# A change to a kernel

A Trainium2 kernel in raw Bass. Each change is traced through the code before it is run; then its result is given, and at the end why.

## The inputs

From the reference program:

~~~python
kernel_name = 'mk_conv_preact_d4_conv_nchw64_r2_d1e8b8'
~~~

The reference program's inputs, by name, type and shape:

~~~text
x: float32 [32, 32, 32, 32]
L0_conv_Wg: float32 [32, 8]
L0_conv_bg: float32 [8]
L0_conv_Wexp: float32 [8, 32, 32, 3, 3]
L0_conv_bexp: float32 [8, 32]
L1_conv_w_route: float32 [4, 32]
L1_conv_b_route: float32 [4]
L1_conv_w_experts: float32 [4, 32, 32, 3, 3]
L2_conv_codebook: float32 [512, 32]
L3_conv_w_grid: float32 [18, 32]
L3_conv_b_grid: float32 [18]
L3_conv_w_conv: float32 [32, 32, 3, 3]
~~~

## The kernel

This version passes the check below. Parts that the changes do not touch are left out, as marked.

~~~python
from contextlib import ExitStack
import numpy as np
import concourse.bass as bass
from concourse import mybir
ALU = mybir.AluOpType
ACT = mybir.ActivationFunctionType
AX = mybir.AxisListType
F32 = mybir.dt.float32
U32 = mybir.dt.uint32
BF16 = mybir.dt.bfloat16
F16 = mybir.dt.float16
B, C, H, W = 32, 32, 32, 32
PIX = H * W
IMG = 4
GROUPS = B // IMG
P = IMG * C
PS = 8
NV = H // PS + 1
PATCHES = NV * NV
WIN = PS + 2
G0 = NV * PS + 2
WROW = WIN * WIN
CUT = PS * WIN
E0 = 8
ROWN = NV * PS * PS
E1 = 4
G1 = W + 2
TAPS = 9
BLK = 4
NBLK = W // BLK
XB = 4
KC = NBLK // XB
XW = BLK + 1
SET = IMG
THIRDS = 3
DENSE = TAPS // THIRDS
TURNED = 2
NEAR = TURNED * DENSE
CORNERS = 4
FETCHED = 5
LEAD = 3
FILLS = 2 * CORNERS
TENTS = 3
SPREADS = 4
SHIFT = 21
STEP = 5
PARTED = [0, 1, 2, 3, 5]
ZR = IMG * TAPS
FW = W + 1
CODES = 512
CCH = CODES // 128
TILES = PIX // 128
CHUNKS = TILES
TC = TAPS * C
PARTK = TC // 3
EPS = 1e-5
EXPERT = 3 * C * 3 * C
PIECES = 4
PICK = EXPERT // PIECES
ITEMS = PATCHES * IMG
SLICES = 3
XS = IMG * NV * CUT
SLICE = XS + IMG * NV * 3 * C
RAW = SLICE + PIX // 128 * IMG * CORNERS * C
KEPT = 4
XS1 = 2560
SLICED = 16 * (3 * IMG + 1)
GROUP_TILES = 32
WHOLE = float(3 << 22)
FAR = 35.0
MIDDLE = FAR * (NBLK - 1) / 2 + (H + 1) / 2
PARTS = 3
INPUTS = ["x", "Wg", "bg", "Wexp", "bexp", "w_route", "b_route", "w_mix", "codebook", "codebook_t",
          "w_grid", "b_grid", "w_conv", "ident", "gate_of", "ones",
          "code_at", "first_rank", "grid", "row_at", "column_at", "image_at"]
def build(nc, A):
    ctx = ExitStack()
    with ctx:
        def sb(name, shape, dt=F32):
            return ctx.enter_context(nc.sbuf_tensor(name, shape, dt))
        def bank(name):
            return ctx.enter_context(nc.psum_tensor(name, [128, 512], F32))
        def sem(name):
            return ctx.enter_context(nc.semaphore(name))
        ident = sb("ident_sb", [128, 128])
        spread = sb("spread", [2 * E0, 2, C])
        ones = sb("ones_sb", [128, 128])
        code_at = sb("code_at_sb", [128, CCH])
        rank = sb("rank_sb", [ITEMS, E0])
        grid = sb("grid_sb", [128, 2, TILES * TAPS])
        wg = sb("wg_sb", [C, E0])
        bg = sb("bg_sb", [ITEMS, E0])
        wmix = sb("wmix", [3 * C, E1, 3 * C])
        wroute = sb("wroute", [128, IMG, E1])
        broute = sb("broute", [128, E1])
        cb2 = sb("cb2", [128, CODES])
        negone = sb("negone", [C, 1])
        codes_b = sb("codes_b", [128, PARTS, CCH * C], BF16)
        wgrid = sb("wgrid", [128, IMG * 2 * TAPS])
        bgrid = sb("bgrid", [128, 2 * TAPS])
        wc = sb("wc", [PARTK, 3, C])
        row_at = sb("row_at_sb", [128, KC])
        column_at = sb("column_at_sb", [128, XW])
        image_at = sb("image_at_sb", [128, IMG])
        kept = sb("kept", [128, KEPT, PIX])
        stats = sb("stats", [128, 2, 6])
        mv = sb("mv", [128, 2])
        ve = sb("ve", [128, 1])
        sd = sb("sd", [128, 1])
        nr = sb("nr", [128, 4])
        xp0 = sb("xp0", [128, G0 * G0])
        arena = sb("arena", [128, RAW + IMG * KC * XW * C])
        slice0 = sb("slice0", [128, SLICE])
        slices = [slice0[:], arena[:, 0:SLICE], arena[:, SLICE:2 * SLICE]]
        xs0 = [a[0:3 * C, 0:XS].rearrange("p (i n s) -> p i n s", i=IMG, s=CUT) for a in slices]
        w0 = [a[0:3 * C, XS:].rearrange("p (n i d o) -> p n i d o", i=IMG, d=3, o=C) for a in slices]
        win = arena[:, 0:PATCHES * WROW].rearrange("p (n s) -> p n s", s=WROW)
        flat = arena[:, 0:CHUNKS * 128].rearrange("p (n c) -> p n c", c=128)
        zrow = arena[0:96, CHUNKS * 128:CHUNKS * 128 + TURNED * 128].rearrange("p (m n) -> p m n", m=TURNED)
        quads = arena[:, SLICE:RAW].rearrange("p (n i k c) -> p n i k c", i=IMG, k=CORNERS, c=C)
        raw = arena[:, RAW:].rearrange("p (k x n) -> p k x n", k=KC, x=XW)
        wsum = sb("wsum", [128, PATCHES])
        feat = sb("feat", [ITEMS, C])
        feat_t = sb("feat_t", [C, ITEMS])
        lg = sb("lg", [ITEMS, 6, E0])
        mx = sb("mx", [ITEMS, 4])
        expert = sb("expert", [ITEMS, PIECES], U32)
        rt_t = sb("rt_t", [2 * E0, PATCHES, IMG])
        gb = sb("gb", [128, 2, PATCHES])
        yc_sb = sb("yc", [128, NV * ROWN])
        yc = yc_sb[:]
        yb = arena[:, SLICE:SLICE + NV * ROWN]
        xp1 = sb("xp1", [128, G1 * G1])
        sm1 = sb("sm1", [128, 4, IMG, E1])
        mix = sb("mix", [3 * C, IMG, 3 * C])
        xn2 = sb("xn2", [128, PIX + W + 1])
        xs2 = sb("xs2", [128, 2, 128])
        onehot = sb("onehot", [128, CCH, CODES], BF16)
        diag = sb("diag", [128, IMG, 128], F16)
        spelt = sb("spelt", [128, IMG * 128], F16)
        ident_h = sb("ident_h", [128, 128], F16)
        ones_h = sb("ones_h", [128, 128], F16)
        top = sb("top", [128, IMG, 8])
        code = sb("code", [128, IMG, 8], U32)
        code_f = sb("code_f", [128, 2, IMG])
        q2 = arena[:, SLICE + NV * ROWN:SLICE + NV * ROWN + PIX]
        pos = sb("pos", [128, 2, IMG, TILES * TAPS])
        near = sb("near", [128, 2, IMG, TILES, NEAR, XW])
        block_sb = sb("block", [128, G0 * NV])
        block = block_sb[:, 0:IMG * TILES * NEAR].rearrange("p (n d) -> p n d", d=NEAR)
        rowsum = block_sb[:].rearrange("p (h v) -> p h v", h=G0)
        z = sb("z", [128, TILES, IMG, NEAR])
        zs = sb("zs", [128, SPREADS, NEAR * 128])
        whole = sb("whole", [128, 2, IMG * TILES * DENSE])
        cell = sb("cell", [128, IMG * TILES * DENSE])
        part = sb("part", [128, 2, 2, IMG * TILES * DENSE])
        index = sb("index", [128, 2, IMG * TILES * DENSE], U32)
        shares = sb("shares", [128, 2, IMG * TILES * DENSE, 2, 2])
        fetched = sb("fetched", [128, FETCHED, DENSE, CORNERS * C])
        codes = zs[:, 0, 0:CCH * C]
        tent = sb("tent", [128, TENTS, KC, NEAR, 128])
        xs1 = arena[0:3 * C, XS1:XS1 + IMG * H * G1].rearrange("p (i n) -> p i n", i=IMG)
        tent_flat = tent[:].rearrange("p u c d n -> p (u c d n)")
        first_picked = [arena[0:ITEMS, XS1:XS1 + PICK], arena[0:ITEMS, XS1 + PICK:XS1 + 2 * PICK],
                        tent_flat[0:ITEMS, 0:PICK], tent_flat[0:ITEMS, PICK:2 * PICK]]
        picked = [arena[0:ITEMS, PICK * (h % 2):PICK * (h % 2 + 1)] for h in range(PIECES)]
        picture = sb("picture", [128, 2, IMG, KC, XW * C])
        strip = sb("strip", [128, 2, TURNED, DENSE * XW, C])
        samp = sb("samp", [128, 2, TC])
        samp_t = sb("samp_t", [PARTK, SET, 3, 128])
        fin = sb("fin", [128, PIX])
        cbsq = fin[0:C, 0:CODES]
        codes_rest = fin[:, CODES:CODES + CCH * C]
        P0, P1, P2, P3, P4, P5, P6, PT = [bank(f"bank{n}") for n in range(8)]
        PO = PT[:, 384:512]
        PP = [P0, P1, P2, P3, P4]
        STRIPS = [P3, P5, P6]
        SCORES = [P0, P1]
        CELLS = [P2, P4]
        w_dram = nc.dram_tensor("picked_weights", [ITEMS, PIECES, PICK], F32).ap()
        win_dram = nc.dram_tensor("windows", [IMG, C * PATCHES, WROW], F32).ap()
        sum_dram = nc.dram_tensor("window_means", [IMG, C * PATCHES], F32).ap()
        y_dram = nc.dram_tensor("y_patches", [IMG, C * PATCHES, PS * PS], F32).ap()
        flat_dram = [nc.dram_tensor(f"flat_{h}", [H * FW, IMG * C], F32).ap() for h in range(2)]
        z_dram = [nc.dram_tensor(f"z_rows_{h}", [TILES * IMG, NEAR * 128], F32).ap() for h in range(2)]
        quad_dram = [nc.dram_tensor(f"quads_{h}", [PIX * IMG, CORNERS * C], F32).ap() for h in range(2)]
        loaded = sem("loaded")
        loaded_later = sem("loaded_later")
        zeroed = sem("zeroed")
        sq_ready = sem("sq_ready")
        norms_ready = sem("norms_ready")
        x_loaded = [sem(f"x_loaded{n}") for n in range(KEPT)]
        var_ready = sem("var_ready")
        sd_ready = sem("sd_ready")
        win_ready = sem("win_ready")
        win_out = [sem(f"win_out{i}") for i in range(IMG)]
        sliced = [sem(f"sliced{n}") for n in range(SLICES)]
        expert_ready = sem("expert_ready")
        w_picked = [sem(f"w_picked{h}") for h in range(PIECES)]
        w_out = [sem(f"w_out{h}") for h in range(PIECES)]
        wsum_ready = sem("wsum_ready")
        wsum_out = sem("wsum_out")
        feat_loaded = sem("feat_loaded")
        feat_turned = sem("feat_turned")
        feat_sb = sem("feat_sb")
        logit_ready = sem("logit_ready")
        diff_ready = sem("diff_ready")
        exp_ready = sem("exp_ready")
        route_ready = sem("route_ready")
        route_t = sem("route_t")
        route_t_sb = sem("route_t_sb")
        gate_done = sem("gate_done")
        gate_ready = sem("gate_ready")
        conv0_done = sem("conv0_done")
        conv0_read = sem("conv0_read")
        yc_done = sem("yc_done")
        y_out = [sem(f"y_out{i}") for i in range(IMG)]
        y_in = sem("y_in")
        pooled = sem("pooled")
        xn1_ready = sem("xn1_ready")
        stacked = [sem(f"stacked{n}") for n in range(2)]
        rlog_ready = sem("rlog_ready")
        z_ready = sem("z_ready")
        ez_ready = sem("ez_ready")
        bd_ready = sem("bd_ready")
        conv1_done = sem("conv1_done")
        x2_ready = sem("x2_ready")
        xn2_ready = sem("xn2_ready")
        staged2 = sem("staged2")
        score_done = sem("score_done")
        score_read = sem("score_read")
        code_ready = sem("code_ready")
        diag_ready = sem("diag_ready")
        spelt_done = sem("spelt_done")
        spelt_sb = sem("spelt_sb")
        onehot_ready = sem("onehot_ready")
        q_done = sem("q_done")
        q_read = sem("q_read")
        xn3_ready = sem("xn3_ready")
        off_done = sem("off_done")
        cells_t = sem("cells_t")
        cells_sb = sem("cells_sb")
        flat_sb = sem("flat_sb")
        flat_out = [sem(f"flat_out{r}") for r in range(4)]
        pads_out = sem("pads_out")
        quads_out = sem("quads_out")
        index_ready = sem("index_ready")
        gathered = [sem(f"gathered{u}") for u in range(FETCHED)]
        rows_ready = sem("rows_ready")
        columns_ready = sem("columns_ready")
        away_ready = sem("away_ready")
        part_ready = sem("part_ready")
        part_sb = sem("part_sb")
        near_ready = sem("near_ready")
        xn0_ready = sem("xn0_ready")
        rows_turned = sem("rows_turned")
        rows_sb = sem("rows_sb")
        rows_out = sem("rows_out")
        spread_in = [sem(f"spread_in{u}") for u in range(SPREADS)]
        picture_loaded = [sem(f"picture_loaded{q}") for q in range(XB)]
        strip_read = sem("strip_read")
        picture_ready = sem("picture_ready")
        tent_ready = sem("tent_ready")
        strip_done = sem("strip_done")
        samp_ready = sem("samp_ready")
        summing = sem("summing")
        summed = sem("summed")
        samp_turned = sem("samp_turned")
        samp_sb = sem("samp_sb")
        conv3_done = sem("conv3_done")
        result_sb = sem("result_sb")
        fin_ready = sem("fin_ready")
        stored = [sem(f"stored{h}") for h in range(2)]
        engines = ctx.enter_context(nc.Block())
        PLACE = {}
        reached = -SHIFT
        for name, many in (("row0", 4), ("row1", 4), ("row2", 4), ("row3", 4), ("y", 8), ("features", 1), ("pool", 6),
                           ("mix", 3), ("conv1", 2), ("norm2", 4), ("scores", STEP * TILES), ("spell", 3), ("pick", 2),
                           ("norm3", 2), ("rows", 3), ("near", 6)):
            PLACE[name] = (reached, reached + many)
            reached += many
        def thirds_at(g, name, first=0, end=None):
            lo, hi = PLACE[name]
            base = THIRDS * GROUP_TILES * (g - 1) + lo
            return range(max(base + first, 0), max(base + (hi - lo if end is None else end), 0))
        ALL = GROUPS * GROUP_TILES
        LEFT = THIRDS * (ALL - GROUP_TILES) - SHIFT
        MOST = (NV - 1) * NV
        SUMMED = LEFT // THIRDS
        def root_at(g, n):
            if n == 0:
                return max(4 * g - 3, 0)
            return 4 * g + n + (1 if g < GROUPS - 1 else 0)
        @engines.sync
        def _(sp):
            for dst, src in (
                (ident[:], A["ident"]), (spread[:, 0, :], A["gate_of"]), (code_at[:], A["code_at"]),
                (ones[:], A["ones"]), (rank[:], A["first_rank"]), (grid[:], A["grid"]),
                (bg[:], A["bg"].partition_broadcast(ITEMS)), (wg[:], A["Wg"]),
                (row_at[:], A["row_at"]), (column_at[:], A["column_at"].partition_broadcast(128)),
                (image_at[:], A["image_at"].partition_broadcast(128)),
            ):
                sp.dma_start(dst, src).then_inc(loaded, 16)
            sp.wait_ge(zeroed, 1)
            sp.dma_start(spread[0:E0, 1, :], A["bexp"]).then_inc(loaded, 16)
            for i in range(IMG):
                r = slice(C * i, C * (i + 1))
                sp.dma_start(wgrid[r, 2 * TAPS * i:2 * TAPS * (i + 1)], A["w_grid"]).then_inc(loaded, 16)
            def store(b, h):
                sp.wait_ge(fin_ready, 2 * b + h + 1)
                sp.dma_start(A["out"][P * b:P * (b + 1), 512 * h:512 * (h + 1)],
                             fin[:, 512 * h:512 * (h + 1)]).then_inc(stored[h], 16)
            def spread_rows(N):
                if N >= ALL:
                    return
                b, n = divmod(N, GROUP_TILES)
                if n == 0:
                    sp.wait_ge(rows_out, 16 * (b + 1))
                if N >= SPREADS:
                    sp.wait_ge(tent_ready, N - SPREADS + 1)
                src = z_dram[b % 2]
                sp.dma_start(zs[:, N % SPREADS, :],
                             bass.AP(src.tensor, src.offset + NEAR * 128 * n, [[0, 128], [1, NEAR * 128]])
                             ).then_inc(spread_in[N % SPREADS], 16)
            def load_picture(b):
                for r in range(4):
                    sp.wait_ge(flat_out[r], 16 * (b + 1))
                if b == 0:
                    sp.wait_ge(pads_out, 16 * 2)
                else:
                    sp.wait_ge(picture_ready, IMG * b)
                src = flat_dram[b % 2]
                for q in range(XB):
                    sp.dma_start(raw[H * q:H * (q + 1)].rearrange("p k x n -> p k (x n)"),
                                 bass.AP(src.tensor, src.offset + IMG * C * BLK * q,
                                         [[FW * IMG * C, H], [XB * BLK * IMG * C, KC], [1, XW * IMG * C]])
                                 ).then_inc(picture_loaded[q], 16)
            def third(J):
                N, d = divmod(J, THIRDS)
                if d > 0:
                    return
                b, n = divmod(N, GROUP_TILES)
                spread_rows(N + SPREADS + 1)
                if n == 5 and b > 0:
                    store(b - 1, 1)
                if n == 21:
                    store(b, 0)
            def features_out(k):
                sp.wait_ge(wsum_ready, k + 1)
                sp.dma_start(sum_dram.rearrange("i (c n) -> (i c) n", c=C), wsum[:]).then_inc(wsum_out, 16)
            def features_in(k):
                sp.wait_ge(wsum_out, 16 * (k + 1))
                sp.dma_start(feat[:], sum_dram.rearrange("i (n c) -> n i c", c=C)).then_inc(feat_loaded, 16)
            def windows(k):
                sp.wait_ge(win_ready, k + 1)
                if k > 0:
                    sp.wait_ge(sliced[0], SLICED * 2 * k)
                    sp.wait_ge(sliced[1], SLICED * 2 * k)
                    sp.wait_ge(sliced[2], SLICED * k)
                for i in range(IMG):
                    sp.dma_start(win_dram[i].rearrange("(c n) s -> c (n s)", c=C),
                                 win[C * i:C * (i + 1)].rearrange("p n s -> p (n s)")).then_inc(win_out[i], 16)
            def store_weights(k, h):
                sp.wait_ge(w_picked[h], 16 * (k + 1))
                sp.dma_start(w_dram[:, h, :], picked[h] if k else first_picked[h]).then_inc(w_out[h], 16)
            def stack_rows(g):
                sp.wait_ge(xn1_ready, g + 1)
                for i in range(IMG):
                    for dy in range(3):
                        sp.dma_start(xs1[C * dy:C * (dy + 1), i], xp1[C * i:C * (i + 1), G1 * dy:G1 * (dy + H)]
                                     ).then_inc(stacked[i // 2], 16)
            def load_slice(k, v):
                if v >= SLICES:
                    sp.wait_ge(conv0_done, NV * k + v - SLICES + 1)
                elif v == 0:
                    for i in range(IMG):
                        sp.wait_ge(win_out[i], 16 * (k + 1))
                    for h in range(PIECES):
                        sp.wait_ge(w_out[h], 16 * (k + 1))
                    if k > 0:
                        sp.wait_ge(conv0_done, NV * k - 1)
                elif k > 0:
                    for r in range(4):
                        sp.wait_ge(flat_out[r], 16 * k)
                    sp.wait_ge(rows_out, 16 * k)
                    if v == 2:
                        sp.wait_ge(quads_out, 16 * k)
                s = v % SLICES
                for i in range(IMG):
                    a = win_dram[i].rearrange("(p c) s -> c p s", c=C)[:, NV * v:NV * (v + 1)]
                    for dy in range(3):
                        sp.dma_start(xs0[s][C * dy:C * (dy + 1), i], a[:, :, dy * WIN:dy * WIN + CUT]
                                     ).then_inc(sliced[s], 16)
                sp.dma_start(w0[s].rearrange("p n i d o -> p (n i) (d o)"),
                             w_dram[IMG * NV * v:IMG * NV * (v + 1)].rearrange("n h (p w) -> (h p) n w", w=3 * C)
                             ).then_inc(sliced[s], 16)
            def front(g):
                k = g + 1 if g + 1 < GROUPS else None
                def at(name, first=0, end=None):
                    for J in thirds_at(g, name, first, end):
                        third(J)
                full = MOST * C // PATCHES
                def y_out_rows(part, rows, n0, n1):
                    sp.wait_ge(yc_done, NV * g + rows)
                    if part == 0 and g > 0:
                        sp.wait_ge(y_in, 16 * 2 * IMG * g)
                    for i in range(IMG):
                        sp.dma_start(y_dram[i].rearrange("(p c) s -> c p s", c=C)[:, n0:n1],
                                     yc[C * i:C * (i + 1), PS * PS * n0:PS * PS * n1].rearrange(
                                         "c (p s) -> c p s", s=PS * PS)).then_inc(y_out[i], 16)
                def y_in_rows(part, c0, c1):
                    for i in range(IMG):
                        sp.wait_ge(y_out[i], 16 * (2 * g + part + 1))
                        sp.dma_start(yb[C * i + c0:C * i + c1, :],
                                     y_dram[i].rearrange("(c n) s -> c (n s)", c=C)[c0:c1]).then_inc(y_in, 16)
                at("row0", 0, 4)
                if g > 0:
                    load_slice(g, 2)
                at("row0", 4)
                load_slice(g, SLICES)
                for v in range(1, NV - 1):
                    at(f"row{v}")
                    if v + SLICES < NV:
                        load_slice(g, v + SLICES)
                    if v == 2 and k:
                        features_out(k)
                y_out_rows(0, NV - 1, 0, MOST)
                if k:
                    features_in(k)
                y_in_rows(0, 0, full)
                y_out_rows(1, NV, MOST, PATCHES)
                at("y", 0, 3)
                y_in_rows(1, full, C)
                at("y", 3)
                if k:
                    windows(k)
                at("features")
                stack_rows(g)
                at("pool")
                at("mix")
                at("conv1")
                at("norm2")
                for t in range(TILES):
                    at("scores", STEP * t, STEP * (t + 1))
                    if t % 2 == 1 and k:
                        store_weights(k, t // 2)
                at("spell")
                at("pick")
                if k:
                    load_slice(k, 0)
                at("norm3")
                at("rows")
                at("near", 0, 3)
                load_picture(g)
                at("near", 3)
                if k:
                    load_slice(k, 1)
                if g == 0:
                    for N in range(SPREADS + 1):
                        spread_rows(N)
            features_out(0)
            features_in(0)
            windows(0)
            for h in range(PIECES):
                store_weights(0, h)
            for v in range(SLICES):
                load_slice(0, v)
            for g in range(GROUPS):
                front(g)
            for J in range(LEFT, THIRDS * ALL):
                third(J)
            store(GROUPS - 1, 1)
            for h in range(2):
                sp.wait_ge(stored[h], 16 * GROUPS)
        @engines.gpsimd
        def _(pool):
            pool.wait_ge(zeroed, 1)
            for h in range(2):
                dst = flat_dram[h]
# ... lines 480 to 520 left out
            def windows(k):
                pool.wait_ge(xn0_ready, k + 1)
                if k > 0:
                    pool.wait_ge(conv0_done, NV * k)
                    for h in range(PIECES):
                        pool.wait_ge(w_picked[h], 16 * k)
                for v in range(NV):
                    a = grid0[:, PS * v:PS * v + WIN, :]
                    m = pool.tensor_copy(win[:, NV * v:NV * (v + 1), :].rearrange("p n (r q) -> p n r q", q=WIN),
                                         bass.AP(a.tensor, a.offset, [a.ap[0], [PS, NV], [G0, WIN], [1, WIN]]))
                m.then_inc(win_ready, 1)
            def subtract(g):
                pool.wait_ge(columns_ready, g + 1)
                if g > 1:
                    pool.wait_ge(strip_read, TURNED * GROUP_TILES * (g - 1))
                e = near[:, g % 2].rearrange("p i t d x -> p (i t d) x")
                e = e.rearrange("p (n d) x -> p n d x", d=NEAR)
                v = pos[:, 0].rearrange("p i (t k) -> p (i t) k", k=TAPS)[:, :, 0:NEAR].unsqueeze(3)
                shape = [128, IMG * TILES, NEAR, XW]
                pool.tensor_tensor(e, v.broadcast_to(shape),
                                   column_at[:].unsqueeze(1).unsqueeze(1).broadcast_to(shape), ALU.subtract
                                   ).then_inc(away_ready, 1)
# ... lines 543 to 560 left out
            for g in range(GROUPS):
                k = g + 1 if g + 1 < GROUPS else None
                def at(name, first=0, end=None):
                    for J in thirds_at(g, name, first, end):
                        third(J)
# ... lines 566 to 570 left out
                at("y", 3)
                for name in ("features", "pool", "mix", "conv1", "norm2"):
                    at(name)
                for h in range(PIECES):
                    if k:
                        pick_weights(k, h)
                    at("scores", 2 * STEP * h, 2 * STEP * (h + 1))
                for name in ("spell", "pick", "norm3", "rows"):
                    at(name)
                subtract(g)
                at("near")
                if g == 0:
                    for N in range(LEAD):
# ... lines 584 to 588 left out
        def _(act):
            def load_x(k):
                if k >= KEPT:
                    act.wait_ge(fin_ready, 2 * (k - KEPT + 1))
                act.dma_start(kept[:, k % KEPT, :], A["x"][P * k:P * (k + 1), :]).then_inc(x_loaded[k % KEPT], 16)
            def root(g, n):
                act.wait_ge(var_ready, root_at(g, n) + 1)
                act.activation(sd[:], ve[:], ACT.Sqrt).then_inc(sd_ready, 1)
            def copy_result(k):
                t = k % TILES
                if t % 4 == 0 and k >= TILES:
                    act.wait_ge(stored[t // 4], 16 * (k // TILES))
                act.wait_ge(conv3_done, k + 1)
                act.copy(fin[:, 128 * t:128 * (t + 1)], PO).then_inc(result_sb, 1)
            def copy_samples(N):
                act.wait_ge(samp_turned, N + 1)
                act.copy(samp_t[:, N % SET], PT[0:PARTK, 0:384].rearrange("p (r n) -> p r n", r=3)).then_inc(samp_sb, 1)
# ... lines 606 to 619 left out
            def order_picture(b, i):
                if b >= GROUPS:
                    return
                if i == 0:
                    for q in range(XB):
                        act.wait_ge(picture_loaded[q], 16 * (b + 1))
                if b > 1:
                    act.wait_ge(strip_done, TURNED * (GROUP_TILES * (b - 1) - IMG + i + 1))
                act.copy(picture[:, b % 2, i].rearrange("p k (x c) -> p k x c", c=C),
                         raw[:, :, :, C * i:C * (i + 1)]).then_inc(picture_ready, 1)
            def third(J):
                N, d = divmod(J, THIRDS)
                if d == 1 and N > 1:
                    copy_samples(N - 2)
                if d == THIRDS - 1 and N % SET == 1 and N > SET:
                    copy_result(N // SET - 1)
                if d == 0 and N % GROUP_TILES >= GROUP_TILES - IMG:
                    order_picture(N // GROUP_TILES + 1, N % GROUP_TILES - GROUP_TILES + IMG)
                make_tent(N + 2, d)
            def route(k):
                act.wait_ge(diff_ready, k + 1)
                act.activation(lg[:, 2], lg[:, 1], ACT.Exp).then_inc(exp_ready, 1)
            def front(g):
                k = g + 1 if g + 1 < GROUPS else None
                def at(name, first=0, end=None):
                    for J in thirds_at(g, name, first, end):
                        third(J)
                if k and k >= KEPT:
                    load_x(k)
                at("row0", 0, 4)
                if k:
                    root(k, 0)
                at("row0", 4)
                for v in range(1, NV - 1):
                    at(f"row{v}")
                at("y")
                at("features")
                root(g, 1)
                at("pool", 0, 2)
                act.wait_ge(z_ready, g + 1)
                act.activation(sm1[:, 2], sm1[:, 1], ACT.Exp, scale=-1.0).then_inc(ez_ready, 1)
                at("pool", 2)
                at("mix")
                if k:
                    route(k)
                at("conv1")
                root(g, 2)
                act.wait_ge(xn2_ready, g + 1)
                def stage(t, i):
                    n = IMG * (TILES * g + t) + i
                    if n >= IMG:
                        act.wait_ge(score_done, n - IMG + 1)
                    act.copy(xs2[2 * C * (i % 2):2 * C * (i % 2) + C, i // 2, :], xn2[C * i:C * (i + 1), 128 * t:128 * (t + 1)]).then_inc(staged2, 1)
                def spell(t):
                    act.wait_ge(code_ready, TILES * g + t + 1)
                    if TILES * g + t > 0:
                        act.wait_ge(spelt_done, TILES * g + t)
                    for i in range(IMG):
                        m = act.activation(diag[:, i, :], ident_h[:], ACT.Copy, scale=code_f[:, t % 2, i:i + 1])
                    m.then_inc(diag_ready, 1)
                def copy_spelt(t):
                    act.wait_ge(spelt_done, TILES * g + t + 1)
                    if TILES * g + t > 0:
                        act.wait_ge(onehot_ready, TILES * g + t)
                    act.copy(spelt[:], P2[:, :]).then_inc(spelt_sb, 1)
                for i in range(IMG):
                    stage(0, i)
                at("norm2")
                for t in range(TILES):
                    for i in range(IMG):
                        if t < TILES - 1:
                            stage(t + 1, i)
                        at("scores", STEP * t + PARTED[i], STEP * t + PARTED[i + 1])
                        if i == 0 and t > 0:
                            spell(t - 1)
                        if i == 1 and t > 0:
                            copy_spelt(t - 1)
                spell(TILES - 1)
                at("spell")
                copy_spelt(TILES - 1)
                at("pick")
                root(g, 3)
                at("norm3")
                if k:
                    for h in range(PIECES):
                        act.wait_ge(w_out[h], 16 * (k + 1))
                def copy_cells(f):
                    k, h = divmod(f, 2)
                    act.wait_ge(cells_t, FILLS * g + f + 1)
                    cells = CELLS[h][:, :].rearrange("p (n c) -> p n c", c=128)
                    if k == 0:
                        act.copy(flat[:, 4 * h:4 * (h + 1)], cells).then_inc(flat_sb, 1)
                    act.copy(quads[:, 4 * h:4 * (h + 1), :, k, :],
                             CELLS[h][:, :].rearrange("p (n i c) -> p n i c", n=4, c=C)).then_inc(cells_sb, 1)
# ... lines 714 to 717 left out
                for r in range(4):
                    act.dma_start(bass.AP(dst.tensor, dst.offset + FW * IMG * C * r,
                                          [[IMG * C, W], [4 * FW * IMG * C, CHUNKS], [1, IMG * C]]),
                                  flat[W * r:W * (r + 1)]).then_inc(flat_out[r], 16)
                at("rows")
                act.wait_ge(rows_turned, g + 1)
                act.copy(zrow, P0[0:96, 0:TURNED * 128].rearrange("p (m n) -> p m n", m=TURNED)).then_inc(rows_sb, 1)
# ... lines 725 to 727 left out
                for f in range(2, FILLS):
                    copy_cells(f)
                    at("near", f - 2, f - 1)
                act.wait_ge(cells_sb, FILLS * (g + 1))
                act.dma_start(quad_dram[g % 2].rearrange("(n p i) c -> p n (i c)", p=128, i=IMG),
# ... lines 733 to 735 left out
                act.wait_ge(away_ready, g + 1)
                e = near[:, g % 2].rearrange("p i t d x -> p (i t d x)")
                act.activation(e, e, ACT.Abs)
                act.drain()
# ... lines 740 to 761 left out
        def _(dve):
            def x_of(g):
                return kept[:, g % KEPT, :]
            def stat(src, h):
                dve.bn_stats(stats[:, h, :], src[:, h * 512:(h + 1) * 512])
# ... lines 767 to 817 left out
            def third(J):
# ... lines 819 to 823 left out
                if d < TURNED:
                    dve.wait_ge(strip_done, TURNED * N + d + 1)
                    if d == 0 and N >= 2:
                        dve.wait_ge(summed, min(N - 1, SUMMED))
                    w = near[:, b % 2, i, t, DENSE * d:DENSE * (d + 1)].rearrange("p d x -> p (d x)").unsqueeze(2)
                    dve.tensor_tensor(strip[:, N % 2, d], STRIPS[(TURNED * N + d) % 3][:, 0:DENSE * XW * C].rearrange(
                        "p (n c) -> p n c", c=C), w.broadcast_to([128, DENSE * XW, C]), ALU.mult
# ... lines 831 to 859 left out
            def add_x(b, h):
                dve.wait_ge(result_sb, TILES * b + 4 * (h + 1))
                c = slice(512 * h, 512 * (h + 1))
                dve.tensor_tensor(fin[:, c], fin[:, c], x_of(b)[:, c], ALU.add).then_inc(fin_ready, 1)
            grid0 = xp0[:].rearrange("p (h w) -> p h w", w=G0)
            def normalise(k):
                dve.wait_ge(x_loaded[k % KEPT], 16 * (k // KEPT + 1))
                if k > 0:
                    dve.wait_ge(win_ready, k)
                norm(k, 0, x_of(k), grid0[:, 1:H + 1, 1:W + 1]).then_inc(xn0_ready, 1)
            def features(k):
                dve.drain()
                a = xp0[:]
                dve.tensor_reduce(rowsum, bass.AP(a.tensor, a.offset, [a.ap[0], [G0, G0], [PS, NV], [1, WIN]]),
                                  AX.X, ALU.add)
                dve.drain()
                a = rowsum
                dve.tensor_reduce(wsum[:].rearrange("p (v h) -> p v h", h=NV),
                                  bass.AP(a.tensor, a.offset, [a.ap[0], [PS * NV, NV], [1, NV], [NV, WIN]]),
                                  AX.X, ALU.add)
                dve.drain()
                dve.tensor_scalar(wsum[:], wsum[:], 1.0 / (WIN * WIN), None, ALU.mult).then_inc(wsum_ready, 1)
            def copy_features(k):
                dve.wait_ge(feat_turned, k + 1)
                dve.tensor_copy(feat_t[:], P4[0:C, 128:128 + ITEMS]).then_inc(feat_sb, 1)
# ... lines 885 to 904 left out
            def gates(k):
                dve.wait_ge(exp_ready, k + 1)
                dve.tensor_reduce(mx[:, 2:3], lg[:, 2], AX.X, ALU.add)
                dve.drain()
                dve.reciprocal(mx[:, 3:4], mx[:, 2:3])
                dve.drain()
                dve.tensor_scalar(lg[:, 5], lg[:, 4], mx[:, 3:4], None, ALU.mult).then_inc(route_ready, 1)
            def copy_route(k):
                dve.wait_ge(route_t, k + 1)
                dve.tensor_copy(rt_t[:].rearrange("p n i -> p (n i)"), P4[0:2 * E0, 256:256 + ITEMS]).then_inc(route_t_sb, 1)
            def copy_gates(k):
                dve.wait_ge(gate_done, k + 1)
                dve.tensor_copy(gb[:].rearrange("p a n -> p (a n)"), P4[:, 384:384 + 2 * PATCHES]).then_inc(gate_ready, 1)
            def front(g):
                k = g + 1 if g + 1 < GROUPS else None
                xres = x_of(g)
                def at(name, first=0, end=None):
                    for J in thirds_at(g, name, first, end):
                        third(J)
                def gate(v):
                    dve.wait_ge(conv0_done, NV * g + v + 1)
                    y = yc[:, v * ROWN:(v + 1) * ROWN].rearrange("p (n s) -> p n s", s=PS * PS)
                    n = slice(NV * v, NV * (v + 1))
                    shape = [128, NV, PS * PS]
                    dve.tensor_tensor(y, PP[v % 2][:, 0:ROWN].rearrange("p (n s) -> p n s", s=PS * PS),
                                      gb[:, 1, n].unsqueeze(2).broadcast_to(shape), ALU.add).then_inc(conv0_read, 1)
                    dve.drain()
                    dve.scalar_tensor_tensor(out=y, in0=y, scalar=0.0, in1=gb[:, 0, n].unsqueeze(2).broadcast_to(shape),
                                             op0=ALU.max, op1=ALU.mult).then_inc(yc_done, 1)
                dve.drain()
                for v in range(NV - 1):
# ... lines 936 to 939 left out
                    if v == 1 and k:
                        features(k)
                    at(f"row{v}", 4)
                gate(NV - 1)
                at("y")
                if k:
                    copy_features(k)
                at("features")
                dve.wait_ge(y_in, 16 * 2 * IMG * (g + 1))
                for v in range(H // PS):
# ... lines 950 to 977 left out
                for e in range(E1):
                    for i in range(IMG):
                        share = sm1[0:3 * C, 0, i, e:e + 1]
                        if e == 0:
                            dve.tensor_scalar(mix[:, i], wmix[:, e, :], share, None, ALU.mult)
                        else:
                            m = dve.scalar_tensor_tensor(out=mix[:, i], in0=wmix[:, e, :], scalar=share, in1=mix[:, i],
                                                         op0=ALU.mult, op1=ALU.add)
                    if e == 1:
                        at("pool", 4)
                    dve.drain()
                m.then_inc(bd_ready, 1)
                at("mix")
                if k:
                    route(k)
                def second_residual(h):
                    dve.wait_ge(conv1_done, 2 * g + h + 1)
                    x = xres[:, 512 * h:512 * (h + 1)]
                    dve.tensor_tensor(x, x, PP[1 + h][:, :], ALU.add).then_inc(x2_ready, 1)
                second_residual(0)
                if k:
                    gates(k)
                at("conv1")
                dve.drain()
                stat(xres, 0)
# ... lines 1003 to 1006 left out
                norm(g, 2, xres, xn2[:, 0:PIX]).then_inc(xn2_ready, 1)
                at("norm2")
                def unit(t, i):
                    n = IMG * (TILES * g + t) + i
                    dve.wait_ge(score_done, n + 1)
                    dve.max(top[:, i, :], SCORES[n % 2][:, :])
                    dve.drain()
                    dve.max_index(code[:, i, :], top[:, i, :], SCORES[n % 2][:, :]).then_inc(score_read, 1)
                def compare(t):
                    dve.wait_ge(spelt_sb, TILES * g + t + 1)
                    if TILES * g + t > 0:
                        dve.wait_ge(q_done, TILES * g + t)
                    for c in range(CCH):
                        m = dve.tensor_scalar(onehot[:, c, :], spelt[:], code_at[:, c:c + 1], None, ALU.is_equal)
                    m.then_inc(onehot_ready, 1)
                def residual(h):
                    c = slice(512 * h, 512 * (h + 1))
                    dve.wait_ge(q_done, TILES * g + 4 * (h + 1))
                    dve.tensor_tensor(q2[:, c], P4[:, :], xn2[:, c], ALU.subtract).then_inc(q_read, 1)
                    dve.drain()
                    dve.tensor_tensor(q2[:, c], q2[:, c], xn2[:, c], ALU.add)
                    dve.drain()
                    dve.tensor_tensor(xres[:, c], xres[:, c], q2[:, c], ALU.add)
                    dve.drain()
                for t in range(TILES):
                    for i in range(IMG):
# ... lines 1033 to 1035 left out
                        if i == IMG - 2:
                            dve.drain()
                            dve.tensor_copy(code_f[:, t % 2, :], code[:, :, 0]).then_inc(code_ready, 1)
                        at("scores", STEP * t + PARTED[i], STEP * t + PARTED[i + 1])
                        if i == 2 and t > 0:
                            compare(t - 1)
# ... lines 1042 to 1045 left out
                    if t == 5:
                        residual(0)
                        stat(xres, 0)
                at("spell")
                compare(TILES - 1)
                at("pick")
                residual(1)
                norm(g, 3, xres, xn2[:, 0:PIX]).then_inc(xn3_ready, 1)
                at("norm3")
                dve.wait_ge(off_done, g + 1)
                if g > 0:
# ... lines 1057 to 1086 left out
                dve.tensor_tensor(z[:].rearrange("p t i d -> p i t d"), u.rearrange("p (i t) d -> p i t d", i=IMG),
                                  py.rearrange("p (i t) d -> p i t d", i=IMG), ALU.add).then_inc(rows_ready, 1)
                at("rows")
                q = pos[:].rearrange("p a i (t k) -> p (a i t) k", k=TAPS)[:, :, NEAR:]
                low = whole[:].rearrange("p a (n d) -> p (a n) d", d=DENSE)
# ... lines 1092 to 1104 left out
                dve.scalar_tensor_tensor(out=index[:, g % 2].rearrange("p (i n) -> p i n", i=IMG),
                                         in0=cell[:].rearrange("p (i n) -> p i n", i=IMG), scalar=float(IMG),
                                         in1=image_at[:].unsqueeze(2).broadcast_to([128, IMG, TILES * DENSE]),
                                         op0=ALU.mult, op1=ALU.add).then_inc(index_ready, 1)
                at("near")
                dve.wait_ge(part_sb, g + 1)
                for r in range(2):
                    dve.tensor_tensor(shares[:, g % 2, :, r, :], part[:, :, 0].rearrange("p x n -> p n x"),
                                      part[:, r, 1].unsqueeze(2).broadcast_to([128, IMG * TILES * DENSE, 2]), ALU.mult)
            normalise(0)
            features(0)
            dve.wait_ge(loaded, LOADS)
            copy_features(0)
# ... lines 1118 to 1128 left out
        def _(pe):
            def convolve(k):
                pe.wait_ge(samp_sb, SET * (k + 1))
                for r in range(3):
                    for i in range(IMG):
                        m = pe.matmul(PO[C * i:C * (i + 1), :], wc[:, r, :], samp_t[:, i, r, :],
                                      start=(r == 0), stop=(r == 2))
                m.then_inc(conv3_done, 1)
            def turn_samples(N):
                pe.wait_ge(samp_ready, N + 1)
                if N < SUMMED:
                    pe.wait_ge(summed, N + 1)
                if N > 0:
                    pe.wait_ge(samp_sb, N)
                if N >= SET:
                    pe.wait_ge(result_sb, N // SET)
                for r in range(3):
                    m = pe.transpose(PT[0:PARTK, 128 * r:128 * (r + 1)], samp[:, N % 2, PARTK * r:PARTK * (r + 1)],
                                     ident[:])
                m.then_inc(samp_turned, 1)
# ... lines 1149 to 1161 left out
            def third(J):
                N, d = divmod(J, THIRDS)
                if d < TURNED:
                    strips(N, d)
                if d == 0 and N > 1:
                    turn_samples(N - 2)
                if d == 1 and N % SET == 1 and N > SET:
                    convolve(N // SET - 1)
            def features(k):
                pe.wait_ge(feat_loaded, 16 * (k + 1))
                if k == 0:
                    pe.wait_ge(loaded, LOADS)
                else:
                    pe.wait_ge(cells_sb, FILLS * (k - 1))
                pe.transpose(P4[0:C, 128:128 + ITEMS], feat[:], ident[0:ITEMS, 0:ITEMS]).then_inc(feat_turned, 1)
            def weigh_features(k):
                pe.wait_ge(feat_sb, k + 1)
                pe.matmul(P4[0:ITEMS, 0:E0], feat_t[:], wg[:], start=True, stop=True).then_inc(logit_ready, 1)
            def turn_route(k):
                pe.wait_ge(route_ready, k + 1)
                pe.transpose(P4[0:2 * E0, 256:256 + ITEMS], lg[:, 4:6].rearrange("p a e -> p (a e)"),
                             ident[0:ITEMS, 0:ITEMS]).then_inc(route_t, 1)
            def spread_gates(k):
                pe.wait_ge(route_t_sb, k + 1)
                for a in range(2):
                    for i in range(IMG):
                        m = pe.matmul(P4[C * i:C * (i + 1), 384 + PATCHES * a:384 + PATCHES * (a + 1)], spread[:, a, :],
                                      rt_t[:, :, i], start=True, stop=True)
                m.then_inc(gate_done, 1)
            def front(g):
                k = g + 1 if g + 1 < GROUPS else None
                def at(name, first=0, end=None):
                    for J in thirds_at(g, name, first, end):
                        third(J)
# ... lines 1196 to 1215 left out
                if k:
                    features(k)
                at("features")
                if k:
                    weigh_features(k)
# ... lines 1221 to 1223 left out
                at("pool", 4)
                at("mix")
                pe.wait_ge(bd_ready, g + 1)
                for n in range(2):
# ... lines 1228 to 1231 left out
                for h in range(2):
                    for dx in range(3):
                        for i in range(IMG):
                            m = pe.matmul(PP[1 + h][C * i:C * (i + 1), :], mix[:, i, C * dx:C * (dx + 1)],
                                          grid1[:, i, H // 2 * h:H // 2 * (h + 1), dx:dx + W],
                                          start=(dx == 0), stop=(dx == 2))
                    m.then_inc(conv1_done, 1)
                    if h == 0:
                        at("conv1")
                at("norm2")
                pe.wait_ge(x2_ready, 2 * (g + 1))
                def scores(t, i):
                    n = IMG * (TILES * g + t) + i
                    pe.wait_ge(staged2, n + 1)
                    if n >= 2:
                        pe.wait_ge(score_read, n - 1)
                    half = slice(2 * C * (i % 2), 2 * C * (i % 2 + 1))
                    pe.matmul(SCORES[n % 2][:, :], xs2[half, i // 2, :], cb2[half, :], start=True, stop=True
                              ).then_inc(score_done, 1)
                def spell(t):
                    pe.wait_ge(diag_ready, TILES * g + t + 1)
                    if TILES * g + t > 0:
                        pe.wait_ge(spelt_sb, TILES * g + t)
                    pe.matmul(P2[:, :], ones_h[:], diag[:].rearrange("p i n -> p (i n)"), start=True, stop=True
                              ).then_inc(spelt_done, 1)
# ... lines 1257 to 1269 left out
                for t in range(TILES):
                    for i in range(IMG):
                        if i % 2 == 0:
                            scores(t, i)
                            scores(t, i + 1)
                        at("scores", STEP * t + PARTED[i], STEP * t + PARTED[i + 1])
                        if i == 0 and t > 1:
                            pick_code(t - 2)
                        if i == 1 and t > 0:
                            spell(t - 1)
                        if i == 1 and t == 0 and k:
                            turn_route(k)
                        if i == 1 and t == 1 and k:
                            spread_gates(k)
                pick_code(TILES - 2)
                at("spell")
                spell(TILES - 1)
                at("pick")
                pick_code(TILES - 1)
                at("norm3")
                pe.wait_ge(xn3_ready, g + 1)
                ht = TILES // 2
# ... lines 1292 to 1296 left out
                def fill(f):
                    k, h = divmod(f, 2)
                    if f >= 2:
                        pe.wait_ge(cells_sb, FILLS * g + f - 1)
                    for d in range(4 * h, 4 * (h + 1)):
                        a = 128 * d + W * (k // 2) + k % 2
                        m = pe.transpose(CELLS[h][:, 128 * (d % 4):128 * (d % 4 + 1)], xn2[:, a:a + 128], ident[:])
                    m.then_inc(cells_t, 1)
                fill(0)
                fill(1)
                at("rows")
                pe.wait_ge(rows_ready, g + 1)
                zt = z[:].rearrange("p t i d -> p (t i d)")
# ... lines 1310 to 1312 left out
                for f in range(2, FILLS):
                    fill(f)
                    at("near", f - 2, f - 1)
            features(0)
            weigh_features(0)
            turn_route(0)
# ... lines 1319 to 1328 left out
LOADS = 16 * (12 + IMG)
LOADS_LATER = 16 * (IMG + 5 + 3)
def constants():
# ... lines 1332 to 1343 left out
    return {
# ... lines 1345 to 1348 left out
        "first_rank": np.tile(np.arange(E0, 0, -1, dtype=f), (ITEMS, 1)),
# ... lines 1350 to 1355 left out
def kernel(**inputs):
# ... lines 1357 to 1377 left out
    aps = {k: nc.dram_tensor(f"in_{k}", arrays[f"in_{k}"].shape, mybir.dt.from_np(arrays[f"in_{k}"].dtype),
                             kind="ExternalInput").ap() for k in INPUTS}
    aps["out"] = nc.dram_tensor("out", (B * C, PIX), F32, kind="ExternalOutput").ap()
# ... lines 1381 to 1384 left out
~~~

## The check

Each version is built for the chip and then run in the instruction-level simulator with its race detector on. The run must end, and the outputs must be finite and agree with the reference within bounds. A version can fail by a data race, a semaphore race, a deadlock, NaN or inf, wrong values, a read of memory that it has not written, or a refusal by the build. The simulator fills memory that was never written with NaN and refuses most reads of bytes that still belong to an earlier tile.

## Change 1, to the kernel above

~~~diff
--- before.py
+++ after.py
@@ -43,8 +43,8 @@
 TENTS = 3
 SPREADS = 4
 SHIFT = 21
-STEP = 5
-PARTED = [0, 1, 2, 3, 5]
+STEP = 4
+PARTED = [0, 1, 2, 3, 4]
 ZR = IMG * TAPS
 FW = W + 1
 CODES = 512
@@ -274,9 +274,7 @@
         engines = ctx.enter_context(nc.Block())
         PLACE = {}
         reached = -SHIFT
-        for name, many in (("row0", 4), ("row1", 4), ("row2", 4), ("row3", 4), ("y", 8), ("features", 1), ("pool", 6),
-                           ("mix", 3), ("conv1", 2), ("norm2", 4), ("scores", STEP * TILES), ("spell", 3), ("pick", 2),
-                           ("norm3", 2), ("rows", 3), ("near", 6)):
+        for name, many in (("row0", 7), ("row1", 7), ("row2", 7), ("row3", 7), ("y", 9), ("features", 1), ("pool", 5), ("mix", 3), ("conv1", 2), ("norm2", 3), ("scores", STEP * TILES), ("spell", 2), ("pick", 2), ("norm3", 2), ("rows", 2), ("near", 5)):
             PLACE[name] = (reached, reached + many)
             reached += many
         def thirds_at(g, name, first=0, end=None):
~~~

### Trace

1. The diff in order.
 - Hunk 1: `STEP` 5 to 4 and the last entry of `PARTED` 5 to 4. It affects the ranges passed to `at("scores", ...)`.
 - Hunk 2: the `PLACE` lengths. row0 to row3 go 4 to 7, y 8 to 9, pool 6 to 5, norm2 4 to 3, spell 3 to 2, rows 3 to 2, near 6 to 5; scores becomes 32. No buffer, bank or semaphore is renamed; only the points where `third(J)` is issued move.

2. Does the total still tile a group? Rows 28, y 37, features 38, pool 43, mix 46, conv1 48, norm2 51, scores 83, spell 85, pick 87, norm3 89, rows 91, near 96. `THIRDS * GROUP_TILES` is 96, so consecutive groups meet: near ends at 75 relative to its base, and the next row0 begins at 96 - 21 = 75. The sum holds.

3. Are the scores sub-ranges exact? For t = 0, i = 0..3 the ranges are 0-1, 1-2, 2-3, 3-4; for t = 7 the last is 31-32. GpSimd's `2 * STEP * h` gives 0-8 up to 24-32. SP's `STEP * t` to `STEP * (t + 1)` also ends at 32. Complete and without overlap.

4. Do the other literal splits fit? `at("row0", 0, 4)` followed by `at("row0", 4)` is now 4 + 3. `at("y", 0, 3)` with `at("y", 3)` is 3 + 6. `at("pool", 0, 2)` with `at("pool", 2)` is 2 + 3, and `at("pool", 4)` is one third. SP's near split is 3 + 2. Some counterparts on DVE, PE and GpSimd are left out and are not guessed at.

5. `near` has another split: on PE, `for f in range(2, FILLS): fill(f); at("near", f - 2, f - 1)`, with `FILLS` = 8. So f = 2..7 asks for 0-1 through 5-6, six thirds, while near now holds five. Is the sixth clipped? `thirds_at` uses `base + (hi - lo if end is None else end)`; an explicit end is not clamped to the length. Nothing clips it.

6. By hand: g = 0 has base -96 and near lo 70, so f = 7 gives max(-21, 0) to max(-20, 0), empty. For g = 1, base is 0, near is 70..75, and f = 7 gives range(75, 76). J = 75 is issued in front(1). In front(2), row0 starts at 96 - 21 = 75. PE's row code is left out, but J = 75 belongs to row0, whose printed owners on ACT issue it there; PE must issue row0 for the passing version to be complete. J = 75 is therefore issued twice on PE. ACT's `copy_cells` loop has the same six trips, so ACT doubles it too. SP, and the printed DVE and GpSimd `at("near")`, issue it once. The last group doubles J = 651, which equals `LEFT`.

7. What does the duplicate do on PE? J = 75 gives N = 25, d = 0: `strips(25, 0)` and `turn_samples(23)`. The latter waits `samp_ready` 24, `summed` 24, `samp_sb` 23 and `result_sb` 5, transposes into `PT[0:PARTK, ...]`, and increments `samp_turned`. The first run takes it to 24, the second to 25. On the second run every wait is already met: `samp_sb` 23 stands for the copy before this one.

8. Who reads that PT region? ACT at J = 76 (N = 25, d = 1): `copy_samples(23)` waits `samp_turned` 24, which the first run satisfies, then copies PT and makes `samp_sb` 24. Does anything order that read with the second transposes? The second run asks only for `samp_sb` 23, and the read asks only for 24 on `samp_turned`. Row0 waits on PE could hardly supply it, since ACT reaches J = 76 only in its own row0 of front(2), and no printed wait makes PE's first row0 third depend on it. So a PE write and an ACT read of one PSUM bank are unordered. The Trainium skill's PSUM page calls such an overlap on one bank and quadrant a collision, reads included.

9. Strips: DVE waits `strip_done` at `TURNED * N + d + 1`, 51 for (25, 0) and 52 for (25, 1). The body of `strips` is left out; if it increments once per call, the repeat makes 52 early and DVE reads P3 before `strips(25, 1)` is done. ACT's repeated `make_tent(27, 0)` is also unseen.

10. Could a hang come first? The repeats only add increments, and the waits shown are `wait_ge`; no printed wait is starved. Wrong values from shifted counts would follow later. The first fault expected is the unordered access to PT (and probably the strip banks) at the boundary of groups 1 and 2: a data race.

Verdict before the run: it fails with a data race (chance of passing: 3 in 100).

### Result

The version failed with a data race.

~~~text
PsumBankConflict: PSUM bank conflict (core 0): Activation READ(bank7) and the earlier PE WRITE(bank7) both use PSUM bank 7, partitions 0-31, and nothing orders them: the earlier instruction is PE instruction #2123 and engine Activation is only synchronized with PE instructions through #2054.
Prior Instruction I-19285 :  PE Matmult out=[dt.float32@bank7_set+256:[[512, 96], [1, 128]]] in=[dt.float32@ident_sb_set:[[128, 128], [1, 128]], dt.float32@samp_set+480:[[576, 128], [1, 96]]] start_tensor_calc=True stop_tensor_calc=True is_transpose=True tile_size=(128, 128) tile_position=(0, 0)  update:S[samp_turned]++1
Current Instruction I-6875 : ACT TensorCopy wait:S[samp_turned]>=24 out=[dt.float32@samp_t_set+1152:[[1536, 96], [1, 384]]] in=[dt.float32@bank7_set:[[512, 96], [1, 384]]]  update:S[samp_sb]++1
~~~

## Trying a fix

Steps 5 to 8 found this. PE #2123 is the repeated transposing matmul of `turn_samples(23)`; the ACT read waits for `samp_turned` 24, already met, and covers PE only through #2054. Changing `near` from 6 to 5 set it off; bounding `end` mends the PE and ACT loops together.

~~~diff
--- before.py
+++ after.py
@@ -281,5 +281,5 @@
             lo, hi = PLACE[name]
             base = THIRDS * GROUP_TILES * (g - 1) + lo
-            return range(max(base + first, 0), max(base + (hi - lo if end is None else end), 0))
+            return range(max(base + first, 0), max(base + (hi - lo if end is None else min(end, hi - lo)), 0))
         ALL = GROUPS * GROUP_TILES
         LEFT = THIRDS * (ALL - GROUP_TILES) - SHIFT
~~~

For f = 7 the range becomes `range(75, 75)`, so PE and ACT issue J = 75 only in the next `row0`. Every explicit end is now bounded by its place, left-out splits included, while the total of 96 and the new lengths stay. The remaining risk is an ordering in left-out lines that rested on the old placement of thirds; the printed waits count absolute N and seem to hold. Chance of passing: 80 in 100.

The patched version passed the check.

The run confirms that bounding `end` removes the conflict and that the new lengths pass; the patched version was not run on a chip. It cures the fault and keeps all of the change; at f = 7 PE and ACT issue no third. The message's operands bear out that #2123 is the repeat: `samp_set+480` is `r` = 2 of an odd N, while `turn_samples(24)` reads the even half and `turn_samples(25)`, which waits for `samp_sb` 25, cannot run ahead of this read. A `near` above 6 would still leave thirds unissued in both loops.

## Why change 1 failed

The rule is the message's bank check: a PE write and an ACT read of one bank in the same 32-partition quadrant need an order. Before the change, near's 6 matched `range(2, FILLS)`, and with each third issued once the waits for `samp_sb` N and for `result_sb` N // SET held each PT reuse.

A chip is exposed too: the Trainium skill's PSUM page says such an overlapping write and read collide. `copy_samples(24)` may also read early. Not run on a chip.

The trace in hindsight. The verdict before the run was right. Steps 5 and 6 decided it, steps 7 and 8 named the very pair, and the message settles step 8's question on ordering.

Steps 6 and 8 inferred PE's row0 from left-out lines. The final J = 651 duplicate on PE and ACT rests on left-out loops. Step 9's early `strip_done` and the repeated `make_tent(27, 0)` were not seen in a run; in the patched version the sixth trip's range is empty, so it issues neither.

To carry over. When a schedule table's section lengths change, compare every hard-coded sub-range with the new length on each engine, even if the total still matches: here an unclipped `end` made PE issue the next section's first third twice.
